# A change to a kernel

A Trainium2 kernel in raw Bass for eight cores. Each change is traced through the code before it is run; then its result is given, and at the end why.

## The inputs

From the reference program:

~~~python
kernel_name = 'mk_flamingo_gated_d2_seqx_r8_ea9c28'
~~~

The reference program's inputs, by name, type and shape, before any split over the cores:

~~~text
x: float32 [4, 256, 256]
ctx_1024: float32 [4, 256, 128]
g_xattn: float32 [2]
g_ffn: float32 [2]
L0_xattn_in_proj_w: float32 [256, 128]
L0_xattn_conv_w: float32 [256, 4]
L0_xattn_conv_b: float32 [256]
L0_xattn_x_proj_w: float32 [40, 256]
L0_xattn_dt_proj_w: float32 [256, 8]
L0_xattn_dt_proj_b: float32 [256]
L0_xattn_A_log: float32 [256, 16]
L0_xattn_D: float32 [256]
L0_ffn_gate_w: float32 [14, 256]
L0_ffn_cls_w: float32 [14, 256]
L0_ffn_extra_scale: float32 [14]
L0_ffn_extra_bias: float32 [14]
L0_ffn_wg: float32 [14, 176, 256]
L0_ffn_wu: float32 [14, 176, 256]
L0_ffn_wd: float32 [14, 256, 176]
L0_ffn_sg: float32 [352, 256]
L0_ffn_su: float32 [352, 256]
L0_ffn_sd: float32 [256, 352]
L1_xattn_in_proj_w: float32 [256, 128]
L1_xattn_conv_w: float32 [256, 1, 4]
L1_xattn_conv_b: float32 [256]
L1_xattn_x_proj_w: float32 [40, 256]
L1_xattn_dt_proj_w: float32 [256, 8]
L1_xattn_dt_proj_b: float32 [256]
L1_xattn_A_log: float32 [256, 16]
L1_xattn_D: float32 [256]
L1_ffn_router_w: float32 [16, 256]
L1_ffn_router_bias: float32 [16]
L1_ffn_Wu: float32 [16, 256, 128]
L1_ffn_Wg: float32 [16, 256, 128]
L1_ffn_Wd: float32 [16, 128, 256]
L1_ffn_Su: float32 [1, 256, 256]
L1_ffn_Sg: float32 [1, 256, 256]
L1_ffn_Sd: float32 [1, 256, 256]
~~~

## The kernel

This version passes the check below. Parts that the changes do not touch are left out, as marked.

~~~python
from contextlib import ExitStack
import concourse.bass as bass
from concourse import mybir
import numpy as np
F32 = mybir.dt.float32
BF16 = mybir.dt.bfloat16
F32R = mybir.dt.float32r
U32 = mybir.dt.uint32
ALU = mybir.AluOpType
ACT = mybir.ActivationFunctionType
AX_X = mybir.AxisListType.X
P = 128
CORES = 8
NB = 4
L = 256
D = 256
DCTX = 128
NH = D // P
OWN = L // NH
NS = 16
DR = 8
TAPS = 4
PAD = TAPS - 1
NQ = NS // 2
UNITS = 2 * NQ
GRP = 32
EXPERTS = (14, 16)
INTER = (176, 128)
SHARED = (352, 256)
PIECE = 256
HIDDEN = tuple(EXPERTS[y] * INTER[y] + SHARED[y] for y in range(2))
NP = tuple(HIDDEN[y] // PIECE for y in range(2))
# ... lines 33 to 38 left out
RW = (2 * EXPERTS[0], EXPERTS[1])
TOKENS = (NH, 1)
FFN = [(0, j, t) for j in range(NP[0] - 2) for t in range(NH)]
FFN += [(0, j, t) for t in range(NH) for j in range(NP[0] - 2, NP[0])]
FFN += [(1, j, 0) for j in range(NP[1])]
FIRST = (0, NP[0] * NH)
BY_TILE = (0, NP[0] - 2, NP[0] - 1)
CHUNKS = D // P
# ... lines 47 to 55 left out
ROW, ROWCOLS = columns((("gates", 4), ("keep", NH), ("scale0", EXPERTS[0]), ("bias0", EXPERTS[0]),
                        ("bias1", EXPERTS[1])))
LAST_UNIT = NQ - 1
# ... lines 59 to 65 left out
HID_PLACES = 4
EARLY_PLACES = 6
DOWN_SPLITS = [(1, j) for j in range(NP[1])]
SPLIT_AT = (3, 6, 9, 12, 15, 18)
LAST_SPLIT, LATE_SPLIT_AT = 6, {1: 7, 2: 8}
EARLY_DOWNS, DOWN_SLOTS = 2, (19, 19)
UNWEIGHED = (0, 1)
# ... lines 73 to 81 stand in the diff
    return sum(1 for y, j, _ in FFN[:i] if (y, j) in DOWN_SPLITS)
def parts_of(i):
    y, j, t = FFN[i]
    if j in BY_TILE:
        return [(blk, slice(t * P, (t + 1) * P), slice(blk * P, (blk + 1) * P)) for blk in range(CHUNKS)]
    return [(t, slice(0, L), slice(0, L))]
def segments(y, j):
    out, f = [], j * PIECE
    while f < (j + 1) * PIECE:
        if f < SHARED[y]:
            e, end = EXPERTS[y], SHARED[y]
        else:
            e = (f - SHARED[y]) // INTER[y]
            end = SHARED[y] + (e + 1) * INTER[y]
        end = min(end, (j + 1) * PIECE)
        out.append((f - j * PIECE, end - j * PIECE, e))
        f = end
    return out
def order():
    o = []
    o.extend([("brep", 0), ("brep", 1), ("crep", 0), ("decay", 0), ("prep", 1), ("bmul", 0)])
    for g in range(NQ):
# ... lines 104 to 116 left out
        if g + 1 < NQ:
            o.append(("crep", g + 1))
        if g >= 2:
            o.append(("sum", g - 2))
    o.extend([("sum", NQ - 2), ("late", 0), ("sum", NQ - 1)])
    o.extend([("gate", 0), ("rest", 1), ("turn_y", 0), ("renorm", 0), ("turn_x", 0), ("x_parts", 0)])
    o.append(("skip", 1))
    slots, reps, creps = {}, {}, {}
    for p in range(NQ):
        k = SCAN_STEP + 2 * p
        reps[k] = [("brep", NQ + p)]
        creps[max(k + 1, CREP_STEP)] = [("crep", NQ + p), ("ccopy", NQ + p)]
        for h in range(NH):
            slots.setdefault(k + h, []).extend([("half_decay", (NQ + p, h)), ("half_scan", (NQ + p, h))])
        slots.setdefault(k + 2, []).append(("cmul", NQ + p))
    for j, k in enumerate(SPLIT_AT):
        slots.setdefault(k, []).extend([("hi", (1, j)), ("lo", (1, j))])
    for j in range(EARLY_DOWNS):
        slots.setdefault(DOWN_SLOTS[j], []).extend([("down_hi", (1, j)), ("down_lo", (1, j))])
    def ffn(y):
        n = NP[y] * TOKENS[y]
        def turn(steps):
            for m in steps:
                if 0 <= m < n:
                    o.extend([("turn_hid", FIRST[y] + m), ("hid_out", FIRST[y] + m)])
        def low(steps):
# ... lines 143 to 151 stand in the diff
            turned = (k - TURN_LAG,) if y else ()
            down = DOWN_AT[y].get(k, (k - DOWN_LAG[y],))
# ... lines 154 to 160 stand in the diff
            elif y == 0:
                o.append(("x_first", 0))
            if k == 0:
                o.append(("logits", y))
            if k < n:
                o.append(("tanh", i))
            turn(turned)
# ... lines 168 to 174 stand in the diff
                o.append(("exp", y))
            if k == 0:
                o.append(("logits_out", y))
            for m in hidden:
# ... lines 179 to 184 left out
                if m < n:
                    o.append(("hidden", FIRST[y] + m))
                    if y == 0 and m in BY_VECTOR:
                        o.append(("weigh", m))
# ... lines 189 to 195 stand in the diff
                o.append(("exp", y))
            o.extend([("down", FIRST[y] + m) for m in down if 0 <= m < n])
            if y == 0:
                o.extend(slots.get(k, []))
# ... lines 200 to 207 left out
    o.extend([("own", 1), ("z_own", 1), ("gate", 1), ("turn_y", 1), ("renorm", 1), ("turn_x", 1), ("x_parts", 1)])
    ffn(1)
    o.append(("add_ffn", 1))
    return o
# ... lines 212 to 218 stand in the diff
        def ps(name, cols=512, on=stack):
            return on.enter_context(nc.psum_tensor(name, [P, cols], F32))
        def sem(name):
            return stack.enter_context(nc.semaphore(name))
# ... lines 223 to 228 left out
        row = sb("row", [P, ROWCOLS])
# ... lines 230 to 244 left out
        down_hi = sb("down_hi", [P, DOWN_PLACES, 2 * D], F32R)
        du = sb("du", [P, 2, NH, L])
        skip = sb("skip", [P, 2, NH, L])
        state = sb("state", [P, STATES, NH * 2 * L])
        c_now = sb("c_now", [P, 2, 2 * L])
        acc = sb("acc", [P, NH, 2, OWN])
        acc_sum = sb("acc_sum", [P, NH, OWN])
        stat = sb("stat", [P, NORMS, 6])
        mv = sb("mv", [P, NORMS, 2])
        rstd = sb("rstd", [P, NORMS])
# ... lines 255 to 257 left out
        z_normed = sb("z_normed", [P, NH, D])
        z_silu = sb("z_silu", [P, NH, L])
        gated = sb("gated", [P, NH, L])
        z_pick = sb("z_pick", [P, NH, OWN])
        z_acc = sb("z_acc", [P, NH, OWN])
        xn_next = sb("xn_next", [P, NH, L])
# ... lines 264 to 271 stand in the diff
        r_e = sb("r_e", [P, NH, NS])
        r_one = sb("r_one", [P, NH])
# ... lines 274 to 279 left out
        hid = sb("hid", [P, HID_PLACES, PIECE])
        hid_hi = sb("hid_hi", [P, 2, 2, P], F32R)
        hid_lo = sb("hid_lo", [P, 2, 2, P], F32R)
        with ExitStack() as early:
# ... lines 284 to 290 left out
            rest = sb("rest", [P, 2, L], on=early)
# ... lines 292 to 299 left out
        ps_t = ps("ps_t")
        ps_out = [ps(f"ps_out{t}") for t in range(NH)]
# ... lines 302 to 304 left out
        conv_s = [sem(f"conv_loaded{y}") for y in range(2)]
        ctx_s = [sem(f"ctx_loaded{y}") for y in range(2)]
# ... lines 307 to 313 stand in the diff
        stored = sem("stored")
        const_set = sem("const_set")
        shared_set = sem("shared_set")
# ... lines 317 to 331 left out
        proj_copied = sem("proj_copied")
# ... lines 333 to 346 left out
        skip_ready = sem("skip_ready")
        brep_psum = sem("brep_psum")
        crep_psum = sem("crep_psum")
        c_copied = sem("c_copied")
# ... lines 351 to 389 left out
        cw_ready = sem("cw_ready")
        wide_hi_done = sem("wide_hi_done")
        wide_lo_done = sem("wide_lo_done")
        gu_psum = sem("gu_psum")
        tanh_done = sem("tanh_done")
# ... lines 395 to 406 stand in the diff
        hid_t_ready = sem("hid_t_ready")
        hid_lo_ready = sem("hid_lo_ready")
# ... lines 409 to 425 left out
        def flat(a):
            return a.rearrange("p a b -> p (a b)")
# ... lines 428 to 435 left out
        def gu_bank(i):
            return ps_gu[i % GU_BANKS] if i < FIRST[1] else (*ps_gu, ps_b)[(i - FIRST[1]) % (GU_BANKS + 1)]
        def gu_before(i):
            return i - GU_BANKS if i < FIRST[1] + GU_BANKS else i - GU_BANKS - 1
        def b_bank(g):
            return (ps_b, ps_x)[g % 2] if g < NQ else ps_b
        def c_bank(g):
            return ps_out[1][:, 0:2 * L] if g < NQ else ps_t[:, 2 * OWN:4 * OWN]
        def halves_done(g, h):
            return NQ + NH * (g - NQ) + h
        def turn_bank(t):
            return (ps_x, ps_t)[t]
# ... lines 448 to 456 stand in the diff
            return ps_x if FFN[i][:2] in DOWN_SPLITS and i % 2 else ps_t
        def hid_before(i):
            return next((m for m in reversed(range(FIRST[1], i)) if hid_bank(m) is hid_bank(i)), None)
        def pool_weighted(g):
            return g + 1 if g < LAST_UNIT - 1 else g + 2
        def wait_weighted(eng, g):
            eng.wait_ge(weighted_by_pool, pool_weighted(g))
            if g == LAST_UNIT:
                eng.wait_ge(weighted_by_vector, 1)
        def state_read(g):
            return (summed, g + 1) if g < NQ else (acc_done, g - NQ + 1)
        def halve_conv(eng, ops, y):
            eng.wait_ge(conv_s[y], 16)
            ops.tensor_scalar(flat(conv_half[:, y]), conv_col(y, "conv"), 0.5, None, ALU.mult).then_inc(conv_halved[y], 1)
        def softplus_rest(eng, ops, y):
            eng.wait_ge(sp_round, y + 1)
            ops.tensor_tensor(sp_q[:, y], sp_w[:, y], sp_q[:, y], ALU.subtract).then_inc(sp_rest, 1)
        def less_high(eng, ops, y):
            eng.wait_ge(b_high, y + 1)
            eng.wait_ge(proj_copied, y + 1)
            ops.tensor_tensor(rest[2 * GRP:, y], rest[2 * GRP:, y], bstack[2 * GRP:, y], ALU.subtract).then_inc(b_rest, 1)
        def less_mid(eng, ops, y):
            eng.wait_ge(b_mid, y + 1)
            ops.tensor_tensor(bstack[3 * GRP:, y], rest[3 * GRP:, y], bstack[3 * GRP:, y],
                              ALU.subtract).then_inc(b_split, 1)
        def softplus_parts(y):
            return [slice(h * L, (h + 1) * L) for h in range(NH)] if y == 0 else [slice(0, NH * L)]
        def unit(g):
            return state[:, g % STATES].rearrange("p (h i l) -> p h i l", h=NH, i=2)
        def cmul(eng, ops, g, halves):
            c = c_now[:, g % 2].rearrange("p (i l) -> p i l", i=2).unsqueeze(1)
            eng.wait_ge(c_copied, g + 1)
            if g == LAST_UNIT:
                eng.wait_ge(scan_half, 1)
            else:
                eng.wait_ge(scan_done, g + 1)
# ... lines 493 to 497 left out
        def _(sp):
            def load(to, src, signal):
                sp.dma_start(to, src).then_inc(signal, 16)
# ... lines 501 to 511 left out
            load(pack[1][:], pack_in[1], pack_s[1])
            load(const[:], const_in, const_s)
            for j in range(EARLY_PLACES):
# ... lines 515 to 521 stand in the diff
            sp.wait_ge(dt_psum, 2)
            sp.wait_ge(b_split, 2)
            sp.wait_ge(a_exp, 2)
            sp.wait_ge(skip_ready, 2)
            for j in range(EARLY_PLACES, NP[0]):
# ... lines 527 to 535 stand in the diff
        @block.gpsimd
        def _(pool):
# ... lines 538 to 540 left out
            nc.gpsimd.memset(minus_half[:], -0.5)
            nc.gpsimd.memset(cw3[:], 0.0)
# ... lines 543 to 549 stand in the diff
                pool.wait_ge(wide_hi_done, j + 1)
# ... lines 551 to 560 stand in the diff
                if n == EARLY_DOWNS:
                    pool.wait_ge(cw_ready, 2)
                pool.wait_ge(down_hi_done, n + 1)
                nc.gpsimd.tensor_tensor(down_lo[:, j], down_w[:, j], down_hi[:, n % DOWN_PLACES].bitcast(F32),
                                        ALU.subtract).then_inc(down_lo_done, 1)
            def weigh_u(y):
                pool.wait_ge(pack_s[y], 16)
                pool.wait_ge(u_ready, NH * (y + 1))
                for h in range(NH):
                    ins = nc.gpsimd.tensor_scalar(skip[:, y, h], u[:, y, h], pk(y, "D")[:, h:h + 1], None, ALU.mult)
                ins.then_inc(skip_ready, 1)
# ... lines 572 to 580 left out
            weigh_u(0)
            for t in range(NH):
                inverse_std(Z_NORM[0] + t)
            def cmul_own(g):
                own = unit(g)[:, :, :, OWN:L]
                c = c_now[:, g % 2, 0:2 * OWN].rearrange("p (i l) -> p i l", i=2)
                pool.wait_ge(c_copied, g + 1)
                pool.wait_ge(scan_done, halves_done(g + 1, 0))
                ins = nc.gpsimd.tensor_tensor(acc[:] if g == NQ else own, own,
                                              c.unsqueeze(1).broadcast_to([P, NH, 2, OWN]), ALU.mult)
                ins.then_inc(weighted_by_pool, 1)
                wait_weighted(pool, g)
                if g == NQ:
                    pool.sem_inc(acc_done, 1)
                else:
                    pool.wait_ge(acc_done, g - NQ)
                    nc.gpsimd.tensor_tensor(acc[:], acc[:], own, ALU.add).then_inc(acc_done, 1)
            for what, arg in steps:
# ... lines 599 to 612 left out
                    lo(arg[1])
                elif what == "down_lo":
# ... lines 615 to 626 stand in the diff
                elif what == "z_own":
                    for t in range(NH):
                        inverse_std(Z_NORM[1] + t)
        @block.scalar
        def _(act):
            def copy(to, src):
                return nc.scalar.activation(to, src, ACT.Identity)
            def hi(j):
                act.wait_ge(raw_s[1][j], 16)
                act.wait_ge(gu_psum, NH * (j + 1))
                copy(wide_hl[:, j, 1], wide_raw[:, j, 0]).then_inc(wide_hi_done, 1)
            def high_down(y, j):
# ... lines 639 to 642 left out
                else:
                    before = DOWN_SPLITS[n - DOWN_PLACES]
                    act.wait_ge(down_done, max(i for i, step in enumerate(FFN) if step[:2] == before) + 1)
                copy(down_hi[:, n % DOWN_PLACES], down_w[:, j]).then_inc(down_hi_done, 1)
# ... lines 647 to 691 left out
            def half_decays(g, h):
# ... lines 693 to 696 left out
                for i in range(2):
                    n = h * NS + 2 * (g - NQ) + i
                    ins = nc.scalar.activation(ps_x[:, i * L + 1:(i + 1) * L], delta[:, 1, h, 1:L], ACT.Exp,
                                               scale=a_neg[:, 1, n:n + 1])
                ins.then_inc(decay_ready, 1)
            def decays(g):
# ... lines 703 to 706 left out
                wait(act, scan_done, g - 1)
                for h in range(NH):
                    for i in range(2):
                        o, n = (h * 2 + i) * L, h * NS + 2 * g + i
                        ins = nc.scalar.activation(ps_decay[g % 2][:, o + 1:o + L], delta[:, 0, h, 1:L], ACT.Exp,
                                                   scale=a_neg[:, 0, n:n + 1])
                ins.then_inc(decay_ready, 1)
            for what, arg in steps:
                if what == "ccopy":
                    cols = 2 * L if arg < NQ else 2 * OWN
                    act.wait_ge(crep_psum, arg + 1)
                    if arg >= 2:
                        wait_weighted(act, arg - 2)
                    copy(c_now[:, arg % 2, 0:cols], c_bank(arg)).then_inc(c_copied, 1)
                elif what == "decay":
                    decays(arg)
                elif what == "half_decay":
                    half_decays(*arg)
                elif what == "hi":
# ... lines 726 to 737 left out
                elif what == "dt":
                    dt_in(1)
                    copy(sp_w[:, 0], dt_bank(1)[:]).then_inc(dt_taken, 1)
                elif what == "dt_exp":
                    dt_exp_of(1)
                elif what == "z_norm":
                    act.wait_ge(z_shifted, NH)
                    for t in range(NH):
                        ins = nc.scalar.activation(z_normed[:, t], x[:, t], ACT.Identity, bias=z_shift[:, 0, t:t + 1],
# ... lines 747 to 763 left out
                elif what == "x_parts":
# ... lines 765 to 768 left out
                    for t in range(TOKENS[arg]):
                        act.wait_ge(xn_psum, NH * arg + t + 1)
                        copy(xn_next[:, :, t * P:(t + 1) * P], turned(t)).then_inc(xn_next_ready, 1)
                elif what == "scores":
                    if arg == 0:
                        ne = EXPERTS[0]
# ... lines 775 to 777 left out
                elif what == "exp":
                    nt, ne = TOKENS[arg], EXPERTS[arg]
                    act.wait_ge(router_exp_in, arg + 1)
                    nc.scalar.activation(r_e[:, 0:nt, 0:ne], r_a[:, 0:nt, 0:ne], ACT.Exp).then_inc(router_exp, 1)
                elif what == "tanh":
                    act.wait_ge(gu_psum, arg + 1)
                    wait(act, hid_done, arg + 1 - HIDS)
                    nc.scalar.activation(th[:, arg % HIDS], gu_bank(arg)[:, 0:PIECE], ACT.Tanh,
                                         scale=0.5).then_inc(tanh_done, 1)
                elif what == "hid_out":
                    act.wait_ge(hid_psum, turned_before(arg) + 1)
                    act.wait_ge(down_done, arg - 1)
# ... lines 790 to 803 stand in the diff
                pe.wait_ge(conv_s[y], 16)
                pe.wait_ge(ctx_s[y], 16)
# ... lines 806 to 808 left out
            def proj(y):
                pe.wait_ge(pack_s[y], 16)
                for h in range(NH):
                    pe.wait_ge(u_ready, NH * y + h + 1)
                    mm = pe.matmul(proj_bank(y)[:, 0:L], pk(y, "xp")[:, h * P:(h + 1) * P], u[:, y, h],
                                   start=(h == 0), stop=(h == 1))
                mm.then_inc(xdbl_psum, 1)
            def dt(y):
                pe.wait_ge(xdt_ready, y + 1)
                if y:
                    pe.wait_ge(proj_copied, 2)
                for h in range(NH):
                    mm = pe.matmul(dt_bank(y)[:, h * L:(h + 1) * L], pk(y, "w_dt")[0:DR + 1, h * P:(h + 1) * P],
                                   xdt[0:DR + 1, y], start=True, stop=True)
                mm.then_inc(dt_psum, 1)
# ... lines 824 to 834 left out
            def rep(bank, g, first, part, done):
                n = part.stop - part.start
                for i in range(2):
                    col = first + 2 * (g % NQ) + i
                    mm = pe.matmul(bank[:, i * n:(i + 1) * n], sel[:, col:col + 1].broadcast_to([P, P]),
                                   bstack[:, g // NQ, part], start=True, stop=True)
                mm.then_inc(done, 1)
            def add_up(g):
                if g == 0:
                    pe.wait_ge(const_s, 16)
                    pe.wait_ge(dt_taken, 1)
                    pe.wait_ge(skip_ready, 1)
                    pe.matmul(ps_out[0][:], ident, flat(skip[:, 0]), start=True, stop=False)
                if g == LAST_UNIT:
                    for n, h in enumerate(reversed(range(NH))):
                        pe.wait_ge(pair_added, n + 1)
                        mm = pe.matmul(ps_out[0][:, h * L:(h + 1) * L], ident, unit(g)[:, h, 0], start=False,
                                       stop=(h == 0))
                elif g == LAST_UNIT - 1:
                    for h in range(NH):
                        pe.wait_ge(weighted_by_pool, g + 1 + h)
                        for i in range(2):
                            mm = pe.matmul(ps_out[0][:, h * L:(h + 1) * L], ident, unit(g)[:, h, i], start=False,
                                           stop=False)
                else:
                    wait_weighted(pe, g)
# ... lines 861 to 873 stand in the diff
                mm.then_inc(done, 1)
            def turn_x(y, t):
                pe.wait_ge(normed_done, NH * y + t + 1)
                turn(turn_bank(t), [normed[:, t, d * P:(d + 1) * P] for d in range(NH)], xn_psum)
            for what, arg in steps:
                if what == "brep":
                    pe.wait_ge(b_split, arg // NQ + 1)
                    if arg == 0:
                        pe.wait_ge(sel_s, 16)
                    wait(pe, dbu_done, arg - 1 if arg < NQ else halves_done(arg, 0))
                    rep(b_bank(arg), arg, 0, slice(0, L), brep_psum)
                elif what == "crep":
                    if arg == 0:
# ... lines 887 to 896 stand in the diff
                    proj(1)
                elif what == "dt":
# ... lines 899 to 915 left out
                elif what == "logits":
                    pe.wait_ge(xn_next_ready, NH * arg + TOKENS[arg])
                    for t in range(TOKENS[arg]):
                        for d in range(NH):
                            mm = pe.matmul(logits_bank(arg)[:, t * 32:t * 32 + RW[arg]], xn_next[:, d, t * P:(t + 1) * P],
                                           router_w[arg][:, d], start=(d == 0), stop=(d == 1))
                    mm.then_inc(logits_psum, 1)
                elif what == "gate_up":
                    y, j, t = FFN[arg]
                    wait(pe, hid_done, gu_before(arg) + 1)
                    if y == 0:
# ... lines 927 to 929 left out
                        for blk, tokens, cols in parts_of(arg):
                            if tokens.stop == L:
                                pe.wait_ge(xn_next_ready, NH)
                            for side in range(2):
                                out_cols = slice(side * PIECE + cols.start, side * PIECE + cols.stop)
                                for d in range(NH):
                                    first = (d * 2 + side) * PIECE + blk * P
# ... lines 937 to 953 left out
                elif what == "turn_hid":
# ... lines 955 to 959 left out
                    for blk in range(2):
                        mm = pe.transpose(hid_bank(arg)[:, blk * P:(blk + 1) * P], hid[:, arg % HID_PLACES, blk * P:(blk + 1) * P],
                                          ident)
                    mm.then_inc(hid_psum, 1)
                elif what == "down":
                    y, j, t = FFN[arg]
                    pe.wait_ge(down_s[j], 16 * (y + 1))
                    if y == 0:
# ... lines 968 to 973 left out
                        for blk, tokens, cols in parts_of(arg):
                            for tile in range(tokens.start // P, tokens.stop // P):
                                at = cols.start + tile * P - tokens.start
                                mm = pe.matmul(ps_out[tile][:, 0:D], hid[:, arg % HID_PLACES, at:at + P],
# ... lines 978 to 988 left out
                    for k, (left, right) in enumerate(parts):
                        if k == 2:
                            pe.wait_ge(hid_lo_ready, splits_before(arg) + 1)
                        for blk in range(2):
                            mm = pe.matmul(ps_out[t][:, 0:D], left[:, arg % 2, blk], right[:, blk * D:(blk + 1) * D],
                                           start=(j == 0 and k == blk == 0),
                                           stop=(j == NP[y] - 1 and k == len(parts) - 1 and blk == 1))
                    mm.then_inc(down_done, 1)
                elif what == "cw_turn":
                    pe.wait_ge(cw_ready, 1)
                    pe.wait_ge(shared_set, NH)
# ... lines 1000 to 1016 stand in the diff
                dve.wait_ge(conv_halved[y], 1)
                for n, k in enumerate(reversed(range(PAD))):
                    for h in range(NH):
# ... lines 1020 to 1023 left out
                        nc.vector.scalar_tensor_tensor(out=xc[:, y, h], in0=in_bank(y, h)[:, k:k + L],
                                                       scalar=conv_half[:, y, h, k:k + 1], in1=xc[:, y, h],
                                                       op0=ALU.mult, op1=ALU.add).then_inc(tap_done[h], 1)
            def silu_conv(y):
                for h in range(NH):
                    dve.wait_ge(conv_tanh, NH * y + h + 1)
                    nc.vector.scalar_tensor_tensor(out=u[:, y, h], in0=v_th[:, y, h * L:(h + 1) * L], scalar=1.0,
                                                   in1=xc[:, y, h], op0=ALU.add, op1=ALU.mult).then_inc(u_ready, 1)
# ... lines 1032 to 1250 left out
            def rank(y):
                nt, ne = TOKENS[y], EXPERTS[y]
# ... lines 1253 to 1255 left out
                total, mk = r_sum[:, 0:nt], mask[:, 0:nt, 0:ne]
# ... lines 1257 to 1261 left out
                for t in range(nt):
                    ins = nc.vector.max(top[:, t], r_a[:, t, 0:ne])
                chain(ins)
                hold()
                for t in range(nt):
                    ins = nc.vector.max_index(top_i[:, t], top[:, t], r_a[:, t, 0:ne])
                chain(ins)
                chain(nc.vector.tensor_copy(top_f[:, 0:nt], top_i[:, 0:nt]))
                for place, to in ((0, mk), (1, a)):
                    ins = nc.vector.tensor_tensor(to, wide(iota[:, 0:ne]),
                                                  top_f[:, 0:nt, place:place + 1].broadcast_to([P, nt, ne]), ALU.is_equal)
                chain(ins)
                chain(nc.vector.tensor_tensor(mk, mk, a, ALU.add))
                if y == 0:
# ... lines 1276 to 1287 stand in the diff
                    chain(nc.vector.reciprocal(total, total))
                    nc.vector.scalar_tensor_tensor(out=cw[:, :, 0:ne], in0=e, scalar=0.5, in1=over(y, total), op0=ALU.mult,
                                                   op1=ALU.mult).then_inc(cw_ready, 1)
            def hidden(i):
# ... lines 1292 to 1294 left out
                if y == 0:
                    wait(dve, down_done, i + 1 - HID_PLACES)
# ... lines 1297 to 1302 left out
                if j:
                    dve.wait_ge(cw_ready, y + 1)
                wait(dve, hid_psum, turned_before(i) + 1 - HID_PLACES)
                for f0, f1, e in segments(y, j):
                    ins = nc.vector.scalar_tensor_tensor(out=to[:, f0:f1], in0=up[:, f0:f1], scalar=cw[:, 0, e:e + 1],
                                                         in1=th[:, i % HIDS, f0:f1], op0=ALU.mult, op1=ALU.mult)
# ... lines 1309 to 1315 stand in the diff
                if what == "bmul":
                    dve.wait_ge(du_ready, 1)
# ... lines 1318 to 1321 left out
                    nc.vector.tensor_tensor(unit(arg), du[:, 0].unsqueeze(2).broadcast_to([P, NH, 2, L]),
                                            b.unsqueeze(1).broadcast_to([P, NH, 2, L]), ALU.mult).then_inc(dbu_done, 1)
                elif what == "scan":
# ... lines 1325 to 1327 left out
                    if arg == LAST_UNIT:
                        half = NH * L
                        nc.vector.tensor_tensor_scan(s[:, 0:half], a[:, 0:half], s[:, 0:half], 0.0, ALU.mult,
                                                     ALU.add).then_inc(scan_half, 1)
                        nc.vector.tensor_tensor_scan(s[:, half:], a[:, half:], s[:, half:], 0.0, ALU.mult,
                                                     ALU.add).then_inc(scan_done, 1)
# ... lines 1334 to 1385 left out
                elif what == "silu":
                    dve.wait_ge(tanh_done, arg + 1)
                    nc.vector.scalar_tensor_tensor(out=th[:, arg % HIDS], in0=th[:, arg % HIDS], scalar=1.0,
                                                   in1=gu_bank(arg)[:, 0:PIECE], op0=ALU.add,
                                                   op1=ALU.mult).then_inc(silu_done, 1)
                elif what == "hidden":
# ... lines 1392 to 1401 stand in the diff
                                            flat(hid_hi[:, arg % 2]).bitcast(F32), ALU.subtract).then_inc(hid_lo_ready, 1)
                elif what == "add_ffn":
                    dve.wait_ge(down_done, len(FFN))
                    nc.vector.scalar_tensor_tensor(out=x_own[:], in0=ps_out[0][:, 0:D], scalar=gate_f[:, 3:4],
                                                   in1=x_own[:], op0=ALU.mult, op1=ALU.add).then_inc(x_added, 1)
def kernel(**inp):
# ... lines 1408 to 1436 left out
    f1 = lambda n: v[f"L1_ffn_{n}"]
    flat = lambda a: a.transpose(1, 0, 2).reshape(D, -1)
    wide1, down1 = expert_weights(
# ... lines 1440 to 1453 stand in the diff
    def of_core(core):
        b, half = divmod(core, NH)
# ... lines 1456 to 1461 left out
        arrays = {**shared, **{n: np.ascontiguousarray(a) for n, a in own.items()}}
        return {n + "_in": a for n, a in arrays.items()}
    per_core = [of_core(c) for c in range(CORES)]
# ... lines 1465 to 1473 stand in the diff
~~~

## The check

Each version is built for the chip and then run in the instruction-level simulator with its race detector on. The run must end, and the outputs must be finite and agree with the reference within bounds. A version can fail by a data race, a semaphore race, a deadlock, NaN or inf, wrong values, a read of memory that it has not written, or a refusal by the build. The simulator fills memory that was never written with NaN and refuses most reads of bytes that still belong to an earlier tile.

## Change 1, to the kernel above

~~~diff
--- before.py
+++ after.py
@@ -73,9 +73,10 @@
 BY_VECTOR = (19, 20, 21)
 BY_POOL = tuple(i for i in range(NP[0] * NH) if i not in UNWEIGHED + BY_VECTOR)
 CW_STEP = 3
-CW_FIRST = {7: 5, 19: 18}
-CW_AT = {4: 2, 5: 3, 6: 4, 19: 19, 20: 20, 21: 21}
-CW_AT.update({k: k - 1 for k in range(7, 19)})
+WEIGH_FIRST = {7: 5, 19: 18}
+WEIGH_AT = {4: 2, 5: 3, 6: 4, 19: 19, 20: 20, 21: 21}
+WEIGH_AT.update({k: k - 1 for k in range(7, 19)})
+CW_PLACES = 4
 SCAN_STEP, CREP_STEP = 3, 5
 DOWN_PLACES = 6
 def splits_before(i):
@@ -143,9 +144,7 @@
             o.extend([("hid_low", FIRST[y] + m) for m in steps if 0 <= m < n and FFN[FIRST[y] + m][:2] in DOWN_SPLITS])
         def cw_out(m):
             if m is not None:
-                o.append(("cw_rep", m))
-                if m in BY_POOL:
-                    o.extend([("cw_copy", m), ("weigh", m)])
+                o.append(("weigh" if m in BY_POOL else "cw_place", m))
         for k in range(max(DOWN_AT[y]) + 1):
             i = FIRST[y] + k
             hidden = HIDDEN_AT.get(k, (k - HIDDEN_LAG[y],)) if y else (k,)
@@ -154,7 +153,7 @@
             if k < n:
                 if y == 0:
                     o.extend(creps.get(k, []))
-                    cw_out(CW_FIRST.get(k))
+                    cw_out(WEIGH_FIRST.get(k))
                 o.append(("gate_up", i))
                 if y == 0:
                     o.extend(reps.get(k, []))
@@ -168,7 +167,7 @@
             if y == 0:
                 if k == CW_STEP:
                     o.append(("cw_turn", 0))
-                cw_out(CW_AT.get(k))
+                cw_out(WEIGH_AT.get(k))
             if k == TOKENS[y]:
                 o.append(("rank", y))
             if k == TOKENS[y] - 1 and k:
@@ -189,7 +188,6 @@
             if y and k == n - 1:
                 o.append(("silu", i))
             if y == 0 and k == 2:
-                o.append(("cw_rest", 0))
                 o.append(("delta_u", 1))
             low(turned)
             if k == 0 and TOKENS[y] == 1:
@@ -212,7 +210,7 @@
 def wait(eng, sem, value):
     if value > 0:
         eng.wait_ge(sem, value)
-def build(nc, x_in, ctx_in, conv_in, pack_in, wide_in, down_in, row_in, const_in, sel_in, expert_in, out):
+def build(nc, x_in, ctx_in, conv_in, pack_in, wide_in, down_in, row_in, const_in, sel_in, cw_far, out):
     with ExitStack() as stack:
         def sb(name, shape, dt=F32, on=stack):
             return on.enter_context(nc.sbuf_tensor(name, shape, dt))
@@ -264,8 +262,7 @@
         xn_hi = sb("xn_hi", [P, NH, OWN], F32R)
         xn_lo = sb("xn_lo", [P, NH, OWN], F32R)
         cw = sb("cw", [P, 1, EXPERTS[1] + 1])
-        cw_t = sb("cw_t", [P, L], BF16)
-        expert = sb("expert", [P, NP[0] * CHUNKS * P], BF16)
+        cw_t = sb("cw_t", [GRP // 2, L])
         lg = sb("lg", [P, NH, 32])
         r_a = sb("r_a", [P, NH, NS])
         r_b = sb("r_b", [P, NH, NS])
@@ -307,7 +304,8 @@
         row_s = sem("row_loaded")
         const_s = sem("const_loaded")
         sel_s = sem("sel_loaded")
-        expert_s = sem("expert_loaded")
+        cw_stored = sem("cw_stored")
+        cw_s = [sem(f"cw_spread{n}") for n in range(CW_PLACES)]
         x_s = sem("x_loaded")
         raw_s = [[sem(f"raw{y}_loaded{j}") for j in range(NP[y])] for y in range(2)]
         down_s = [sem(f"down_loaded{j}") for j in range(NP[0])]
@@ -395,12 +393,8 @@
         silu_done = sem("silu_done")
         hid_done = sem("hid_done")
         cw_psum = sem("cw_psum")
-        cw_high = sem("cw_high")
-        cw_rest_done = sem("cw_rest_done")
-        cw_mid = sem("cw_mid")
-        cw_split = sem("cw_split")
-        cw_rep_psum = sem("cw_rep_psum")
-        cw_copied = sem("cw_copied")
+        cw_turned = sem("cw_turned")
+        cw_placed = sem("cw_placed")
         hid_by_pool = sem("hid_weighed_by_pool")
         hid_by_vector = sem("hid_weighed_by_vector")
         hid_psum = sem("hid_psum")
@@ -448,9 +442,19 @@
         def turned(t):
             return turn_bank(t)[:, 0:D].rearrange("p (d n) -> p d n", d=NH)
         cw_bank = ps_t[:, 0:L]
-        cw_now, cw_rest, cw3 = z_normed, z_silu, z_pick
-        def cw_group(t, a, b):
-            return cw3[:, t, GRP:].rearrange("p (r c) -> p r c", c=GRP)[:, :, a:b]
+        cw_now, cw3 = (z_normed[:, 0], z_normed[:, 1], z_silu[:, 0], z_silu[:, 1]), z_pick
+        def cw_parts(i):
+            j, out = FFN[i][1], []
+            for blk, tokens, cols in parts_of(i):
+                for f0, f1, e in segments(0, j):
+                    f0, f1 = max(f0, blk * P) - blk * P, min(f1, (blk + 1) * P) - blk * P
+                    if f0 < f1:
+                        out.append((slice(f0, f1), cols, e, tokens))
+            return out
+        def cw_place(i):
+            return (i - UNWEIGHED[-1] - 1) % CW_PLACES
+        def cw_spread(i):
+            return 16 * sum(len(cw_parts(m)) for m in range(UNWEIGHED[-1] + 1, i + 1) if cw_place(m) == cw_place(i))
         def turned_before(i):
             return i - FIRST[1]
         def hid_bank(i):
@@ -515,7 +519,6 @@
                 raw(0, j)
             for j in range(NP[0]):
                 down(0, j)
-            load(expert[:], expert_in, expert_s)
             for j in range(EARLY_PLACES):
                 raw(1, j)
             sp.wait_ge(u_ready, 2 * NH)
@@ -527,9 +530,22 @@
                 raw(0, j)
             for j in range(EARLY_PLACES, NP[1]):
                 raw(1, j)
-            for j in range(NP[1]):
+            def down_next(j):
                 sp.wait_ge(down_done, NH * (j + 1))
                 down(1, j)
+            sp.wait_ge(cw_turned, 1)
+            sp.dma_start(cw_far, cw_t[:]).then_inc(cw_stored, 16)
+            sp.wait_ge(cw_stored, 16)
+            for i in range(UNWEIGHED[-1] + 1, FIRST[1]):
+                if i % 2 and i >= 7:
+                    down_next((i - 7) // 2)
+                before = i - CW_PLACES
+                if before in BY_POOL:
+                    sp.wait_ge(hid_by_pool, BY_POOL.index(before) + 1)
+                for rows, cols, e, tokens in cw_parts(i):
+                    weights = cw_far[e:e + 1, tokens].broadcast_to([rows.stop - rows.start, tokens.stop - tokens.start])
+                    sp.dma_start(cw_now[cw_place(i)][rows, cols], weights).then_inc(cw_s[cw_place(i)], 16)
+            down_next(NP[1] - 1)
             sp.wait_ge(x_added, NH + 1)
             sp.dma_start(out, x_own[:]).then_inc(stored, 16)
             sp.wait_ge(stored, 16)
@@ -543,7 +559,7 @@
             nc.gpsimd.memset(cw[:, :, EXPERTS[1]:], 0.5).then_inc(const_set, 1)
             pool.wait_ge(const_set, 1)
             for t in range(NH):
-                nc.gpsimd.memset(cw_group(t, EXPERTS[0], EXPERTS[0] + 1), 0.5).then_inc(shared_set, 1)
+                nc.gpsimd.memset(cw3[:, t, EXPERTS[0]:EXPERTS[0] + 1], 0.5).then_inc(shared_set, 1)
             def lo(j):
                 if j == LAST_SPLIT:
                     pool.wait_ge(acc_whole, 1)
@@ -551,10 +567,9 @@
                 nc.gpsimd.tensor_tensor(wide_hl[:, j, 0], wide_raw[:, j, 0], wide_hl[:, j, 1].bitcast(F32),
                                         ALU.subtract).then_inc(wide_lo_done, 1)
             def weigh_hidden(i):
-                n = BY_POOL.index(i)
                 pool.wait_ge(hid_done, i + 1)
-                pool.wait_ge(cw_copied, n + 1)
-                nc.gpsimd.tensor_tensor(hid[:, i % HID_PLACES], hid[:, i % HID_PLACES], cw_now[:, n % 2],
+                pool.wait_ge(cw_s[cw_place(i)], cw_spread(i))
+                nc.gpsimd.tensor_tensor(hid[:, i % HID_PLACES], hid[:, i % HID_PLACES], cw_now[cw_place(i)],
                                         ALU.mult).then_inc(hid_by_pool, 1)
             def low_down(y, j):
                 n = DOWN_SPLITS.index((y, j))
@@ -615,12 +630,6 @@
                     low_down(*arg)
                 elif what == "weigh" and arg in BY_POOL:
                     weigh_hidden(arg)
-                elif what == "cw_turn":
-                    pool.wait_ge(skip_ready, 2)
-                    pool.wait_ge(cw_mid, 1)
-                    nc.gpsimd.tensor_tensor(cw_t[3 * GRP:], cw_rest[3 * GRP:, 0], cw_t[3 * GRP:],
-                                            ALU.subtract).then_inc(cw_split, 1)
-                    pool.wait_ge(cw_split, 1)
                 elif what == "renorm":
                     for t in range(TOKENS[arg]):
                         inverse_std(X_NORM[arg] + t)
@@ -790,14 +799,12 @@
                     copy(flat(hid_hi[:, arg % 2]), hid_bank(arg)[:, 0:2 * P]).then_inc(hid_t_ready, 1)
                 elif what == "cw_turn":
                     act.wait_ge(cw_psum, 1)
-                    copy(cw_t[:], cw_bank).then_inc(cw_high, 1)
-                    act.wait_ge(cw_rest_done, 1)
-                    copy(cw_t[2 * GRP:], cw_rest[2 * GRP:, 0]).then_inc(cw_mid, 1)
-                elif what == "cw_copy":
-                    n = BY_POOL.index(arg)
-                    act.wait_ge(cw_rep_psum, arg - 1)
-                    wait(act, hid_by_pool, n - 1)
-                    copy(cw_now[:, n % 2], cw_bank).then_inc(cw_copied, 1)
+                    copy(cw_t[:], cw_bank[0:GRP // 2]).then_inc(cw_turned, 1)
+                elif what == "cw_place":
+                    n = BY_VECTOR.index(arg)
+                    act.wait_ge(cw_s[cw_place(arg)], cw_spread(arg))
+                    wait(act, hid_by_vector, n)
+                    copy(cw_bank, cw_now[cw_place(arg)]).then_inc(cw_placed, 1)
         @block.tensor
         def _(pe):
             def in_proj(y):
@@ -861,13 +868,6 @@
                     for i in range(2):
                         mm = pe.matmul(ps_out[0][:], ident, unit(g)[:, :, i], start=False, stop=False)
                 mm.then_inc(summed, 1)
-            copies = [0]
-            reps = [0]
-            def cw_taken():
-                if reps[0] in BY_VECTOR:
-                    pe.wait_ge(hid_by_vector, BY_VECTOR.index(reps[0]) + 1)
-                elif reps[0]:
-                    pe.wait_ge(cw_copied, BY_POOL.index(reps[0]) + 1)
             def turn(bank, tiles, done):
                 for n, tile in enumerate(tiles):
                     mm = pe.transpose(bank[:, n * P:(n + 1) * P], tile, ident)
@@ -887,10 +887,7 @@
                         pe.wait_ge(b_split, 1)
                     else:
                         pe.wait_ge(c_copied, arg)
-                    if arg >= NQ:
-                        cw_taken()
                     rep(c_bank(arg), arg, NS, slice(0, L) if arg < NQ else slice(OWN, L), crep_psum)
-                    copies[0] = arg + 1
                 elif what == "sum":
                     add_up(arg)
                 elif what == "prep":
@@ -1000,17 +997,6 @@
                     for t in range(NH):
                         mm = pe.transpose(cw_bank[:, t * P:(t + 1) * P], cw3[:, t], ident)
                     mm.then_inc(cw_psum, 1)
-                elif what == "cw_rep":
-                    pe.wait_ge(cw_split, 1)
-                    pe.wait_ge(expert_s, 16)
-                    pe.wait_ge(c_copied, copies[0])
-                    cw_taken()
-                    j = FFN[arg][1]
-                    for blk, tokens, cols in parts_of(arg):
-                        first = (j * CHUNKS + blk) * P
-                        mm = pe.matmul(cw_bank[:, cols], expert[:, first:first + P], cw_t[:, tokens], start=True, stop=True)
-                    mm.then_inc(cw_rep_psum, 1)
-                    reps[0] = arg
         @block.vector
         def _(dve):
             def conv(y):
@@ -1276,12 +1262,8 @@
                     chain(nc.vector.scalar_tensor_tensor(out=e, in0=e, scalar=0.5, in1=wide(row_of("scale0")),
                                                          op0=ALU.mult, op1=ALU.mult))
                     dve.wait_ge(shared_set, NH)
-                    for t in range(NH):
-                        three = [P, 3, ne]
-                        ins = nc.vector.scalar_tensor_tensor(out=cw_group(t, 0, ne), in0=e[:, t].unsqueeze(1).broadcast_to(three),
-                                                             scalar=0.5, in1=mk[:, t].unsqueeze(1).broadcast_to(three),
-                                                             op0=ALU.add, op1=ALU.mult)
-                    ins.then_inc(cw_ready, 1)
+                    nc.vector.scalar_tensor_tensor(out=cw3[:, :, 0:ne], in0=e, scalar=0.5, in1=mk, op0=ALU.add,
+                                                   op1=ALU.mult).then_inc(cw_ready, 1)
                 else:
                     chain(nc.vector.tensor_tensor(e, e, mk, ALU.mult))
                     chain(nc.vector.tensor_reduce(total, e, AX_X, ALU.add))
@@ -1309,7 +1291,7 @@
                 ins.then_inc(hid_done, 1)
             def weigh_hidden(i):
                 dve.wait_ge(hid_done, i + 1)
-                dve.wait_ge(cw_rep_psum, i - 1)
+                dve.wait_ge(cw_placed, BY_VECTOR.index(i) + 1)
                 nc.vector.tensor_tensor(hid[:, i % HID_PLACES], hid[:, i % HID_PLACES], cw_bank,
                                         ALU.mult).then_inc(hid_by_vector, 1)
             for what, arg in steps:
@@ -1392,10 +1374,6 @@
                     hidden(arg)
                 elif what == "weigh" and arg in BY_VECTOR:
                     weigh_hidden(arg)
-                elif what == "cw_rest":
-                    dve.wait_ge(cw_high, 1)
-                    nc.vector.tensor_tensor(cw_rest[2 * GRP:, 0], cw_bank[2 * GRP:], cw_t[2 * GRP:],
-                                            ALU.subtract).then_inc(cw_rest_done, 1)
                 elif what == "hid_low":
                     dve.wait_ge(hid_t_ready, turned_before(arg) + 1)
                     nc.vector.tensor_tensor(flat(hid_lo[:, arg % 2]), hid_bank(arg)[:, 0:2 * P],
@@ -1440,14 +1418,12 @@
         np.concatenate([f1("Su")[0], flat(f1("Wu"))], 1), np.concatenate([f1("Sg")[0], flat(f1("Wg"))], 1),
         np.concatenate([f1("Sd")[0], f1("Wd").reshape(-1, D)], 0))
     row = np.arange(P) % GRP
-    owner = np.concatenate([np.full(f1 - f0, e) for j in range(NP[0]) for f0, f1, e in segments(0, j)])
     shared = {
         "conv0": conv_weights(0), "conv1": conv_weights(1), "pack0": packed(0), "pack1": packed(1),
         "wide0": wide0, "wide1": wide1, "down0": down0, "down1": down1,
         "const": np.concatenate([np.eye(P, dtype=np.float32), np.tile(np.arange(NS, dtype=np.float32), (P, 1)),
                                  halves(np.concatenate([f("cls_w"), f("gate_w")], 0).T).reshape(P, -1),
                                  halves(f1("router_w").T).reshape(P, -1)], 1),
-        "expert": ((np.arange(P)[:, None] >= GRP) & (row[:, None] == owner[None, :])).astype(ml_dtypes.bfloat16),
         "sel": ((np.arange(P)[:, None] >= GRP) & (row[:, None] == np.arange(2 * NS)[None, :])).astype(ml_dtypes.bfloat16),
     }
     shared = {n: np.ascontiguousarray(a) for n, a in shared.items()}
@@ -1465,9 +1441,10 @@
     nc = _bacc.Bacc("TRN2", target_bir_lowering=False, num_devices=CORES)
     aps = {n: nc.dram_tensor(n, a.shape, _mybir.dt.from_np(a.dtype), kind="ExternalInput").ap()
            for n, a in per_core[0].items()}
+    cw_far = nc.dram_tensor("cw_far", (GRP // 2, L), _mybir.dt.float32, kind="Internal").ap()
     out = nc.dram_tensor("out", (P, D), _mybir.dt.float32, kind="ExternalOutput").ap()
     layers = lambda n: [aps[f"{n}{y}_in"] for y in range(2)]
     build(nc, aps["x_in"], aps["ctx_in"], layers("conv"), layers("pack"), layers("wide"), layers("down"), aps["row_in"],
-          aps["const_in"], aps["sel_in"], aps["expert_in"], out)
+          aps["const_in"], aps["sel_in"], cw_far, out)
     got = _run(nc, per_core, core_ids=list(range(CORES))).results
     return np.concatenate([got[c]["out"] for c in range(CORES)], 0).reshape(NB, L, D)
~~~

### Trace

1. The diff, hunk by hunk.
- The `CW_*` tables become `WEIGH_*` and `CW_PLACES = 4` is new. `cw_out` emits one step, `weigh` or `cw_place`. The step `cw_rest` goes.
- `cw_t` shrinks to [16, 256] fp32, `expert` goes, and `cw_far` is a DRAM tensor.
- The semaphores become `cw_stored`, `cw_s[0..3]`, `cw_turned` and `cw_placed`.
- `cw_now` is four [P, 256] slices of `z_normed` and `z_silu`. The helpers `cw_parts`, `cw_place` and `cw_spread` are new.
- SP stores `cw_t`, then issues broadcast loads interleaved with the layer-1 `down` loads.
- Pool waits on `cw_s`, and its `cw_turn` branch goes. Act copies 16 rows for `cw_turn` and fills `cw_bank` for `cw_place`.
- PE loses `cw_taken`, `copies` and `cw_rep`. DVE writes one group of `cw3` instead of three and waits on `cw_placed`.

2. Sizes. `NP[0]` = (14*176+352)/256 = 11, so `FIRST[1]` = 22. `NP[1]` = 2304/256 = 9. Items 0 to 17 are pieces 0 to 8; 18 to 21 are (9,t0), (10,t0), (9,t1), (10,t1). SBUF shrinks.

3. Does `cw_t` hold the right rows? `cw3[:, :, 0:ne]` fills columns 0 to 13, the memset puts 0.5 in column 14, and column 15 keeps the zero memset. After the transpose, row e holds expert e over 256 tokens and row 14 is the shared one. `segments` gives `e = EXPERTS[0]` = 14 for shared rows. `copy(cw_t[:], cw_bank[0:GRP // 2])` writes all 16 rows. Values agree, and nothing unwritten is read.

4. Do the broadcasts cover every partition? Item 2 is piece 1, block 0: rows 0:96 from e=14 and 96:128 from e=0. Item 3 has 0:128 from e=0. Item 18 splits columns by block, with tokens 0:128 in both. The segments tile the piece, so each [P, 256] buffer is full. The source repeats rows, which the Trainium skill's DMA page allows for a source; each destination is named once.

5. Can a wait on `cw_s` pass early? `cw_place`: item 2 uses 0, 6 uses 0, 19 uses 1, 21 uses 3. `cw_spread(6)` is 16 times all parts of items 2 and 6, so it needs every increment. Item 6 is issued only after `hid_by_pool >= BY_POOL.index(2) + 1`, and Pool's weighing of item 2 had waited for item 2's total. Item 21 has `before` = 17, which is in `BY_POOL`. The wait always asks for everything issued so far, which closes it; SP's wait on `hid_by_pool` closes the buffer reuse too.

6. DRAM order: `sp.wait_ge(cw_stored, 16)` stands between the store and the first load from `cw_far`, as the DMA page demands of a dependent DMA.

7. Does SP deadlock? `down_next` runs at i = 7, 9, ..., 21 for j = 0 to 7, then j = 8: nine loads. At i = 21 it waits `down_done >= 16`, needing items up to 15, whose weights were issued earlier. At i = 7 it needs items 0 and 1, which take no weights. Act's `down_hi` at step 19 wants down(1,0) and down(1,1), issued at i = 7 and 9. No cycle shows.

8. Are `z_normed` and `z_silu` free? The first broadcast follows `cw_turned`, which follows `cw_psum` and `cw_ready`, hence the router, which depends on layer 0's gated output. Layer 1's later writes are in left-out lines; in step order they come after FFN 0, whose `down` steps need all weighing done. No fault shows there.

9. PSUM bank `ps_t`. Its columns 0:256 are `cw_bank`, and its columns 256:512 are `c_bank(g)` for g >= 8. It is one 2 KiB bank, and the PSUM page says two engines on one bank and quadrant collide even at disjoint columns. Tail first: `crep` 15 is at step 18 and Act's `ccopy` 15 waits `crep_psum` before Act writes `cw_bank` at step 19. `weigh_hidden` on DVE waits `cw_placed`, and the next `cw_place` waits `hid_by_vector`. The tail is ordered.

10. The head: PE `cw_turn` at step 3 writes `cw_bank`, and Act reads it in `copy(cw_t[:], cw_bank[0:GRP // 2]).then_inc(cw_turned, 1)`. `crep` 8 is at step max(4, 5) = 5, ahead of `gate_up` 5. Its wait is now only `pe.wait_ge(c_copied, 8)`, met by `ccopy` 7, long before. Which wait orders PE's write of `ps_t[:, 256:512]` after Act's read? Before the change `cw_rep` 2 at step 4 waited `cw_split`, which followed every read of the transposes, and `crep` called `cw_taken()`. Both are gone, and only SP waits on `cw_turned`.

11. Other PE waits between steps 3 and 5. `gate_up` 4 waits `hid_done` for `gu_before(4) + 1`, an item before 4. Such an item's tanh stands on Act ahead of `cw_turn`, so nothing follows from it. `brep` 9 comes after `gate_up` 5. A `down` of item 2 would carry order through Pool, `cw_s` and `cw_turned`, but its weighing is itself at step 4. `DOWN_LAG` and `DOWN_AT` are not printed, so whether that `down` precedes `crep` 8 is undecided; it would need a lag of two or less. Items 0 and 1 are unweighed, so their `down` steps do not depend on `cw_turned`. On the printed lines nothing orders PE's write after Act's read, both in quadrant 0 of one bank.

12. In time the copy takes a few hundred nanoseconds, and `gate_up` 4 stands between on PE, so an actual overlap is not certain; an ordering detector would still see the pair.

13. Remaining places: `cw_bank` as an fp32 Act output is a legal PSUM write, and `cw_t` starts at partition 0.

14. Forecast: values, counts and deadlock come out clean. The exposed spot is `crep` 8 against Act's `cw_turn` read in bank `ps_t`, which lost its ordering with `cw_taken` and `cw_rep`. A data race by bank conflict is the likeliest failure, softened by the unprinted lag and by the time gap.

Verdict before the run: it fails with a data race (chance of passing: 45 in 100).

### Result

The version failed with a data race.

~~~text
PsumBankConflict: PSUM bank conflict (core 0): Activation READ(ps_t) and the earlier PE WRITE(ps_t) both use PSUM bank 3, partitions 0-31, and nothing orders them: the earlier instruction is PE instruction #133 and engine Activation is only synchronized with PE instructions through #123.
Prior Instruction I-1063 :  PE Matmult out=[dt.float32@ps_t_set+384:[[512, 128], [1, 128]]] in=[dt.bfloat16@bstack_set+384:[[512, 128], [1, 128]], dt.bfloat16@sel_set+17:[[32, 128], [0, 128]]] start_tensor_calc=True stop_tensor_calc=True tile_size=(128, 128) tile_position=(0, 0)  update:S[crep_psum]++1
Current Instruction I-542 : ACT Activation wait:S[cw_psum]>=1 out=[dt.float32@cw_t_set:[[256, 16], [1, 256]]] in=[dt.float32@ps_t_set:[[512, 16], [1, 256]], 0, 1, 0] func=ActivationFunctionType.Identity  update:S[cw_turned]++1
~~~

## Trying a fix

Step 10 found this: PE #133, the second matmul of `crep` 8 (`ps_t_set+384`, `sel_set+17`), meets Activation I-542, the `cw_turn` copy, in bank 3. PE needs a wait on `cw_turned` before that `crep`; the later ones follow Activation through `c_copied`.

~~~diff
--- before.py
+++ after.py
@@ -888,4 +888,6 @@
                     else:
                         pe.wait_ge(c_copied, arg)
+                    if arg == NQ:
+                        pe.wait_ge(cw_turned, 1)
                     rep(c_bank(arg), arg, NS, slice(0, L) if arg < NQ else slice(OWN, L), crep_psum)
                 elif what == "sum":
~~~

`cw_turned` rises when Activation has finished reading `ps_t`, so `crep` 8 then writes the bank in order. Activation's copy stands at step 3 and needs only PE's own step-3 transposes, so no cycle arises. No count or space changes. The remaining risk is a second fault in left-out lines, such as the reuse of `z_silu` or the SP load order, which this early conflict may have hidden. Chance of passing: 82 in 100.

The patched version passed the check.

The pass confirms that one wait on `cw_turned` orders `crep` 8 after Activation's read, and that the check finds no second fault behind it; the patched version was not run on a chip. The patch cures the fault and keeps the whole change. It gives up only PE's freedom to run past the copy: `crep` 8 and what follows it on PE now wait.

## Why change 1 failed

The deciding rule is in the message and on the Trainium skill's PSUM page: two engines on one bank and quadrant need an order, even at disjoint columns. Act's wait for `cw_psum` orders its read after the transposes only, and holds back no later PE write.

In the first kernel `cw_rep` 2, at step 4 on PE, waited for `cw_split`, which follows the last read of the transposes, and `cw_taken()` followed in `crep`. The change deleted both.

By the PSUM page a real overlap on a chip raises `PSUM_COLLISION` and mostly corrupts the read. No run on a chip shows whether the two would overlap there.

The trace in hindsight. The forecast was right, by the real cause. Step 10 decided it: it named `crep` 8, its lone wait on `c_copied`, and the vanished `cw_split` and `cw_taken()`. Step 9 supplied the shared bank.

Step 11 left open whether a `down` of item 2 could order the pair, since `DOWN_LAG` and `DOWN_AT` are not printed; the message settles that nothing does. It also bears out step 12's remark on the detector: the pair is reported for its missing order, with the write as the earlier of the two in the simulated order, and the message does not say that they overlap in time. Step 8 rested on left-out lines for layer 1's writes; the patched version leaves those buffers as the change had them and passes, so the check finds no fault there.

To carry over. When a change removes a wait, or a step that held one, by which an engine followed another engine's access to a PSUM bank, check the first engine's later accesses to that bank in the same quadrants, at other columns too, for an order that still follows that access.
